# A change to a kernel

A Trainium2 kernel in raw Bass. Each change is traced through the code before it is run; then its result is given, and at the end why.

## The inputs

From the reference program:

~~~python
kernel_name = 'mk_metaformer_d4_conv_nhwc256_r4_afb31f'
~~~

The reference program's inputs, by name, type and shape:

~~~text
x: float32 [16, 16, 16, 64]
L0_conv_w1: float32 [64]
L0_conv_b1: float32 [1]
L0_conv_w2: float32 [64]
L0_conv_b2: float32 [1]
L0_conv_w3: float32 [64]
L0_conv_b3: float32 [1]
L0_ffn_attention_mask: float32 [8, 1, 1, 1024]
L0_ffn_wr: float32 [64, 1]
L0_ffn_br: float32 [1]
L0_ffn_w1: float32 [64, 256]
L0_ffn_b1: float32 [256]
L0_ffn_w2: float32 [256, 64]
L0_ffn_b2: float32 [64]
L1_conv_om_kernel: float32 [3, 3, 64, 27]
L1_conv_om_bias: float32 [27]
L1_conv_kernel: float32 [576, 64]
L1_conv_bias: float32 [64]
L1_ffn_gate_w: float32 [64, 8]
L1_ffn_gate_b: float32 [8]
L1_ffn_W1: float32 [8, 64, 128]
L1_ffn_b1: float32 [8, 128]
L1_ffn_W2: float32 [8, 128, 64]
L1_ffn_b2: float32 [8, 64]
L2_conv_W: float32 [64, 64]
L2_ffn_router_w: float32 [8, 64]
L2_ffn_w1: float32 [8, 64, 64]
L2_ffn_b1: float32 [8, 64]
L2_ffn_w2: float32 [8, 64, 64]
L2_ffn_b2: float32 [8, 64]
L3_conv_w: float32 [64, 64, 3, 3]
L3_conv_b: float32 [64]
L3_conv_u1: complex64 [64, 1, 1, 1]
L3_conv_u2: complex64 [1, 64, 1, 1]
L3_conv_u3: complex64 [1, 1, 3, 1]
L3_ffn_Wr: float32 [64, 8]
L3_ffn_br: float32 [8]
L3_ffn_ln_g: float32 [8, 64]
L3_ffn_ln_b: float32 [8, 64]
L3_ffn_W1: float32 [8, 64, 256]
L3_ffn_b1: float32 [8, 256]
L3_ffn_W2: float32 [8, 256, 64]
L3_ffn_b2: float32 [8, 64]
~~~

## The kernel

This version passes the check below. Parts that the changes do not touch are left out, as marked.

~~~python
from contextlib import ExitStack
import concourse.bass as bass
from concourse import mybir
F32 = mybir.dt.float32
F32R = mybir.dt.float32r
BF16 = mybir.dt.bfloat16
I32 = mybir.dt.int32
ALU = mybir.AluOpType
ACT = mybir.ActivationFunctionType
AX = mybir.AxisListType
P = 128
C = 64
# ... lines 13 to 16 left out
E = 8
NB = 8
# ... lines 19 to 30 left out
PAIRS = E // 2
# ... lines 32 to 35 left out
CREDIT = 2
# ... lines 37 to 49 left out
def metaformer(nc, a, out):
    ctx = ExitStack()
    with ctx:
# ... lines 53 to 56 left out
        banks = ctx.enter_context(nc.psum_tensor("banks", [P, 8, 512], F32))
        bank = [banks[:, i, :] for i in range(8)]
# ... lines 59 to 86 left out
        before = sb("before", [P, 2, PIX])
# ... lines 88 to 128 left out
        cwide_rows = sb("cwide", [P, PAIRS * BLK])
# ... lines 130 to 146 left out
        S = view(scratch, 0, (3, 2, BLK))
# ... lines 148 to 156 left out
        b2 = {3: sb("b2_3", [P, PAIRS]), 5: sb("b2_5", [P, PAIRS]), 7: sb("b2_7", [P, PAIRS])}
# ... lines 158 to 174 left out
        select = sb("select", [2 * E, PAIRS, P], F32R)
        cwide = cwide_rows[:].rearrange("p (j n) -> p j n", j=PAIRS)
# ... lines 177 to 226 left out
        vec_step = sem("vec_step")
# ... lines 228 to 249 left out
        block_done = sem("block_done")
# ... lines 251 to 261 left out
        y_ready = sem("y_ready")
# ... lines 263 to 271 left out
        wide_copied = sem("wide_copied")
# ... lines 273 to 298 left out
        tval_ready = sem("tval_ready")
# ... lines 300 to 371 left out
        def _(sp):
# ... lines 373 to 384 left out
            with sp.Fori(0, NB) as b:
                sp.wait_ge(block_done, b + (7 * NB + 1 + CREDIT))
# ... lines 387 to 637 left out
        def _(act):
# ... lines 639 to 652 left out
            def prep_router(b, s, u):
                act.wait_ge(v_turned, b + (NB * s + 1 + CREDIT))
# ... lines 655 to 854 left out
            def wide_out(p, j):
                act.wait_ge(wide_psum, p + 1)
                act.wait_ge(pair_used, p + 1)
                act.activation(cwide[:, j, :], bank[4][:, :], ACT.Copy).then_inc(wide_copied, 1)
# ... lines 859 to 867 left out
            def expert_stage(i, s, s_next, wrap):
                units = units_of(s)
                for u in range(2):
                    m = i * 2 + (MOE0[s] + u)
                    p = i * (2 * PAIRS) + (PAIR0[s] + u * PAIRS)
# ... lines 873 to 942 left out
        def _(pe):
            pe.sem_inc(v_turned, CREDIT)
# ... lines 945 to 1049 left out
            def gate_stage(i, s, s_next, wrap):
                for u in range(2):
                    b = i * 2 + u
                    (slot1 if u == 0 else slot3)(i + STEP0[s], bank[7])
                    if u == 0 or not wrap:
                        pe.wait_ge(vt_ready, b + 2)
                        pe.wait_ge(block_done, b + 2)
# ... lines 1057 to 1061 left out
            def topk_stage(i, s, s_next, wrap):
                for u in range(2):
                    b = i * 2 + u
                    pe.wait_ge(vt_ready, b + (NB * s + 1))
                    pe.wait_ge(block_done, b + (NB * s + 1))
# ... lines 1067 to 1071 left out
                    pe.wait_ge(h_ready, i * 4 + (2 * u + 2 + CREDIT))
# ... lines 1073 to 1076 left out
                    pe.wait_ge(block_done, b + (NB * s + CREDIT))
# ... lines 1078 to 1159 left out
            def deform_stage(i, s, s_next, wrap):
                for u in range(2):
# ... lines 1162 to 1182 left out
                    pe.wait_ge(block_done, b + (NB * s + CREDIT))
# ... lines 1184 to 1266 left out
            def second(i, u, s, q):
# ... lines 1268 to 1270 left out
                p = i * (2 * PAIRS) + (PAIR0[s] + u * PAIRS + j)
                opens = q == 0 or pair_of(s, units[q - 1][0]) != j
                closes = q + 1 == len(units) or pair_of(s, units[q + 1][0]) != j
                pe.wait_ge(h_ready, i * (2 * per) + (CHUNK0[s] + u * per + unit[-1] + 1 + CREDIT))
                if opens:
                    pe.wait_ge(pair_used, p + (PAIR_CREDIT - 1))
                for c in unit:
                    w = weight_of(s, c)
                    h = c % 2
                    y = bank[2 + j % 2][:, :] if s == 5 else bank[2 + j % 2][h * C:(h + 1) * C, :]
                    ins = pe.matmul(y, W2[s][:, w, :], hid[:, c % 4, :], start=opens, stop=closes, skip_group_check=True)
                    ins.then_inc(l2_done, 1)
            def turn_cw(m, p, u, at):
                pe.wait_ge(cw_ready, m + 1)
                pe.wait_ge(wide_copied, p + 1)
                for t in range(NT):
                    ins = pe.transpose(at[0:2 * E, t * P:(t + 1) * P], cw[u][:, t, :].bitcast(F32), ident[:])
                ins.then_inc(cw_turned, 1)
            def widen(m, p, j):
                if j == 0:
                    pe.wait_ge(cwt_ready, m + 1)
                else:
                    pe.wait_ge(wide_copied, p + 1)
                pe.matmul(bank[4][:, :], select[:, j, :], cwT[:], start=True, stop=True).then_inc(wide_psum, 1)
            def turn_back(b, m, s, u):
                pe.wait_ge(sum_ready, m + 1)
                pe.wait_ge(block_done, b + (NB * s + CREDIT))
                for t in range(NT):
                    ins = pe.matmul(bank[5][:, t * C:(t + 1) * C], summed[u][:, t * P:(t + 1) * P], fold[:],
                                    start=True, stop=True)
                ins.then_inc(out_psum, 1)
            def expert_early(s):
                if s == 7:
                    pe.wait_ge(xt_ready, 1)
                    pe.wait_ge(split_ready, SPLITS[s] - 3)
                else:
                    pe.wait_ge(vt_ready, NB * s + 1)
                first(0, 0, s, units_of(s)[0])
                pe.wait_ge(vt_ready, NB * s + 1)
                logits(MOE0[s], s, 0)
            def expert_start(s):
                if s == 3:
                    first(0, 0, s, (1,))
                    return
                if s == 5:
                    last_bias()
                if s == 7:
                    pe.wait_ge(split_ready, SPLITS[s])
                turn_cw(MOE0[s], PAIR0[s], 0, bank[4])
            def expert_stage(i, s, s_next, wrap):
                units = units_of(s)
                for u in range(2):
                    b = i * 2 + u
                    m = b + MOE0[s]
                    p = i * (2 * PAIRS) + (PAIR0[s] + u * PAIRS)
                    more = u == 0 or not wrap
                    for q, unit in enumerate(units):
                        j = pair_of(s, unit[0])
                        if q == 0 or pair_of(s, units[q - 1][0]) != j:
                            widen(m, p + j, j)
                        if q + 1 < len(units):
                            first(i, u, s, units[q + 1])
                        if q == 0 and more:
                            pe.wait_ge(vt_ready, b + (NB * s + 2))
                            pe.wait_ge(lg_ready, m + 1)
                            logits(m + 1, s, 1 - u)
                        second(i, u, s, q)
                        if s in STEP0 and q == 0:
                            if not more:
                                pe.wait_ge(vt_ready, NB * (s + 1) + 1)
                            (slot1 if u == 0 else slot3)(i + STEP0[s], bank[6])
                        if s in STEP0 and u == 0 and q == 2:
                            slot2(i + STEP0[s], bank[6])
                        if s == 7 and q == 5:
                            prep_ahead(turn_v, i, u, s, s_next, wrap)
                    if s in STEP0:
                        pe.wait_ge(ch_act, i * 3 + (3 * STEP0[s] + (4 if u == 0 else 5)))
                    if s != 7 and not (s == 3 and u == 1 and wrap):
                        prep_ahead(turn_v, i, u, s, s_next, wrap)
                    prep_ahead(turn_xn, i, u, s, s_next, wrap)
                    if more:
                        turn_cw(m + 1, p + PAIRS, 1 - u, bank[4])
                        if s == 7:
# ... lines 1354 to 1368 stand in the diff
                        ins = pe.matmul(bank[2 * u + m][:, h * PIX:(h + 1) * PIX], VM[u][image[m], h * P:(h + 1) * P],
# ... lines 1370 to 1378 stand in the diff
                for u in range(2):
                    b = i * 2 + u
                    if u == 0 or not wrap:
# ... lines 1382 to 1388 stand in the diff
                    for j in range(2):
                        for m in range(2):
                            ins = pe.matmul(bank[4 + u][m * C:(m + 1) * C, 0:PIX], tval[u][:, 2 * m + j, :],
                                            sim[u][:, m, j * PIX:(j + 1) * PIX], start=(j == 0), stop=(j == 1),
                                            skip_group_check=True)
                    ins.then_inc(ya_psum, 1)
                    if u == 1 and wrap:
                        expert_early(s_next)
                    prep_ahead(prep, i, u, s, s_next, wrap)
                    pe.wait_ge(ya_ready, b + 1)
                    for h in range(2):
                        ins = pe.transpose(bank[4 + u][:, PIX + h * P:PIX + (h + 1) * P], ya[:, h * P:(h + 1) * P], ident[:])
                    ins.then_inc(y_ready, 1)
            def convolve(b, u):
                pe.wait_ge(vt_ready, b + (6 * NB + 1))
                pe.wait_ge(yt_ready, b + (NB - 1))
                for k in range(TAPS):
                    ins = pe.matmul(bank[4 + u][:, :], Ki_cols[:, k, :, :].rearrange("p j o -> p (j o)"),
                                    window(u, slice(0, 2), k), start=(k == 0), stop=(k == TAPS - 1))
                ins.then_inc(y_ready, 1)
            def conv_stage(i, s, s_next, wrap):
                for u in range(2):
                    b = i * 2 + u
                    if u == 0 or not wrap:
                        convolve(b + 1, 1 - u)
                    else:
                        expert_early(s_next)
                    prep_ahead(prep, i, u, s, s_next, wrap)
                    pe.wait_ge(yt_ready, b + (NB + 1))
                    pe.wait_ge(block_done, b + (NB * s + 1))
                    pe.matmul(bank[2 + u][:, PIX:PIX + 1], ones[0:C, 0:P], ones[0:C, 0:1], start=True, stop=True)
                    for t in range(NT):
                        ins = pe.matmul(bank[2 + u][:, t * C:(t + 1) * C], ct[:, t * P:(t + 1) * P], fold[:],
                                        start=True, stop=True)
                    ins.then_inc(y_turned, 1)
            prep(0, 0, 0)
            sigma_start()
            for s, stage in enumerate((gate_stage, topk_stage, deform_stage, expert_stage, attention_stage,
                                       expert_stage, conv_stage, expert_stage)):
                if s:
                    pe.wait_ge(block_done, NB * s + CREDIT)
                if s == 2:
                    deform_start(s)
                elif s in MOE:
                    expert_start(s)
                elif s == 0:
                    gate_start(s)
                elif s == 1:
                    pe.wait_ge(set_vec, 2)
                    prep(1, s, 1)
                trips(pe, s, stage)
        @block.vector
        def _(vec):
            steps = [0]
            def mark(ins):
                steps[0] += 1
                ins.then_inc(vec_step, 1)
            def settle():
                vec.wait_ge(vec_step, steps[0])
            def link(ins):
                mark(ins)
                settle()
            def rewind():
                if steps[0]:
                    settle()
                vec.sem_clear(vec_step)
                steps[0] = 0
            vec.sem_inc(block_done, CREDIT)
            vec.sem_inc(h_ready, CREDIT)
            vec.sem_inc(pair_used, PAIR_CREDIT)
            vec.sem_inc(wide_copied, 1)
            vec.sem_inc(s_ready, 3)
            def kernel_columns():
                vec.wait_ge(set_pe, 1)
                mark(vec.tensor_copy(Ki[:, 0:8, :].rearrange("i k o -> i (k o)"), bank[0][0:C, :]))
                mark(vec.tensor_copy(Ki[:, 8, :], bank[1][0:C, 0:C]))
                settle()
                vec.nop().then_inc(set_vec, 1)
            def gate_weights():
                vec.wait_ge(gate_loaded, 16 * (len(gate_loads[0]) + len(gate_loads[C])))
# ... lines 1469 to 1546 left out
            def prep_split(b, s, u):
# ... lines 1548 to 1557 left out
            def ahead(part, i, u, s, s_next, wrap):
                if u == 0 and s_next < 8:
                    b, s2 = i * 2 + 2 - wrap, s_next
                elif u == 1 and not wrap:
                    b, s2 = i * 2 + 3, s
                elif s_next in EARLY:
                    b, s2 = 1, s_next
                else:
                    return
                if part is prep_stats:
                    part(b, s2)
                else:
                    part(b, s2, u)
            def split_behind(i, u, s, s_next, wrap):
                if u == 0:
                    prep_split(i * 2 + 1, s, 1)
                elif wrap:
                    prep_split(0, s_next, 0)
                else:
                    prep_split(i * 2 + 2, s, 0)
            def xblock(b):
                return X[:, bass.ds(b * NT, NT), :]
            def gate_stage(i, s, s_next, wrap):
                for u in range(2):
# ... lines 1582 to 1599 left out
                    ahead(prep_stats, i, u, s, s_next, wrap)
# ... lines 1601 to 1614 left out
                    ins.then_inc(block_done, 1)
                    vec.wait_ge(block_done, b + (1 + CREDIT))
                    ahead(prep_norm, i, u, s, s_next, wrap)
                    rewind()
            def topk_stage(i, s, s_next, wrap):
                for u in range(2):
                    b = i * 2 + u
                    ahead(prep_stats, i, u, s, s_next, wrap)
# ... lines 1623 to 1639 left out
                    ahead(prep_norm, i, u, s, s_next, wrap)
# ... lines 1641 to 1644 left out
                    vec.tensor_tensor(xblock(b), XV[:], tmp[:], ALU.add).then_inc(block_done, 1)
                    rewind()
                    vec.wait_ge(block_done, b + (NB * s + 1 + CREDIT))
# ... lines 1648 to 1687 left out
            def deform_start(s):
# ... lines 1689 to 1692 left out
                prep_split(1, s, 1)
# ... lines 1694 to 1699 left out
            def deform_stage(i, s, s_next, wrap):
                for u in range(2):
# ... lines 1702 to 1704 left out
                    ahead = (i * 2 + 2 - wrap, s_next, 0) if u == 0 else (i * 2 + 3 - wrap, s_next, 1)
# ... lines 1706 to 1709 left out
                    prep_stats(*ahead[0:2])
# ... lines 1711 to 1715 left out
                    prep_norm(*ahead)
# ... lines 1717 to 1720 left out
                    prep_split(*ahead)
# ... lines 1722 to 1736 left out
                    vec.tensor_tensor(xblock(b), xblock(b), bank[1][:, PIX:2 * PIX].rearrange("p (t c) -> p t c", t=NT),
                                      ALU.add).then_inc(block_done, 1)
                    if more:
                        product(10)
                    rewind()
                    vec.wait_ge(block_done, b + (NB * s + 1 + CREDIT))
            def wide(ap):
                return ap.rearrange("p (t o) -> p t o", o=1).to_broadcast([P, NT, E])
            def choose(m, s):
                vec.wait_ge(logits_ready, m + 1)
                raw = bank[7][:, 0:NT * E].rearrange("p (t e) -> p t e", t=NT)
                if s != 5:
                    link(vec.tensor_tensor(sc[:], raw, bg[s][:].rearrange("p (o e) -> p o e", o=1).to_broadcast([P, NT, E]),
                                           ALU.add))
                    raw = sc[:]
                link(vec.tensor_reduce(mx[:], raw, AX.X, ALU.max))
                link(vec.tensor_tensor(lg[:], raw, wide(mx[:]), ALU.subtract))
                if s == 3:
                    vec.nop().then_inc(lg_ready, 1)
                link(vec.scalar_tensor_tensor(sc[:], lg[:], 0.0, prio[:], ALU.is_equal, ALU.mult))
                link(vec.tensor_reduce(mx[:], sc[:], AX.X, ALU.max))
                link(vec.tensor_tensor(oh1[:], sc[:], wide(mx[:]), ALU.is_equal))
                link(vec.scalar_tensor_tensor(l2[:], oh1[:], -1e30, lg[:], ALU.mult, ALU.add))
                link(vec.tensor_reduce(m2[:], l2[:], AX.X, ALU.max))
                if s != 3:
                    vec.nop().then_inc(lg_ready, 1)
                link(vec.tensor_tensor(oh2[:], l2[:], wide(m2[:]), ALU.is_equal))
                link(vec.tensor_tensor(sc[:], oh2[:], prio[:], ALU.mult))
                link(vec.tensor_reduce(mx[:], sc[:], AX.X, ALU.max))
                link(vec.tensor_tensor(oh2[:], sc[:], wide(mx[:]), ALU.is_equal))
            def weigh(m, s, u):
                vec.wait_ge(ex_ready, m + 1)
                if s == 3:
                    mark(vec.tensor_reduce(zz[:], ex[:], AX.X, ALU.add))
                    link(vec.tensor_tensor(oh1[:], oh1[:], oh2[:], ALU.add))
                    mark(vec.reciprocal(zz[:], zz[:]))
                    link(vec.tensor_tensor(oh1[:], oh1[:], ex[:], ALU.mult))
                else:
                    mark(vec.tensor_scalar(zz[:], ex2[:], 1.0, None, ALU.add))
                    link(vec.tensor_tensor(oh2[:], oh2[:], wide(ex2[:]), ALU.mult))
                    mark(vec.reciprocal(zz[:], zz[:]))
                    link(vec.tensor_tensor(oh1[:], oh1[:], oh2[:], ALU.add))
                link(vec.tensor_tensor(cwf[:], oh1[:], wide(zz[:]), ALU.mult))
                link(vec.tensor_copy(cw[u][:, :, 0:E], cwf[:]))
                vec.tensor_tensor(cw[u][:, :, E:2 * E], cwf[:], cw[u][:, :, 0:E].bitcast(F32), ALU.subtract).then_inc(cw_ready, 1)
            def weight(i, j, s, u):
                per = MOE[s]
                last = max(c for c in range(per) if pair_of(s, c) == j)
                p = i * (2 * PAIRS) + (PAIR0[s] + u * PAIRS + j)
                vec.wait_ge(l2_done, i * (2 * per) + (CHUNK0[s] + u * per + last + 1 + 4))
                vec.wait_ge(wide_copied, p + 2)
                vec.scalar_tensor_tensor(weighted[:] if j else summed[u][:], bank[2 + j % 2][:, :], b2[s][:, j:j + 1],
                                         cwide[:, j, :], ALU.add, ALU.mult).then_inc(pair_used, 1)
                if j:
                    vec.wait_ge(pair_used, p + (PAIR_CREDIT + 1))
                    add = vec.tensor_tensor(summed[u][:], summed[u][:], weighted[:], ALU.add)
                    if j < PAIRS - 1:
                        link(add)
                    else:
                        add.then_inc(sum_ready, 1)
            def expert_start(s):
                if s == 5:
                    last_bias()
                if s != 3:
                    weigh(MOE0[s], s, 0)
                rewind()
            def expert_stage(i, s, s_next, wrap):
                for u in range(2):
                    b = i * 2 + u
                    m = b + MOE0[s]
                    more = u == 0 or not wrap
                    ahead(prep_stats, i, u, s, s_next, wrap)
                    if more:
                        choose(m + 1, s)
                    weight(i, 0, s, u)
                    if s == 5:
                        link(vec.tensor_tensor(xblock(b), xblock(b), V[u][:], ALU.add))
                    ahead(prep_values, i, u, s, s_next, wrap)
                    if more and s != 3:
                        weigh(m + 1, s, 1 - u)
                    weight(i, 1, s, u)
                    ahead(prep_token, i, u, s, s_next, wrap)
                    weight(i, 2, s, u)
                    if more and s == 3:
# ... lines 1821 to 1826 stand in the diff
                    vec.tensor_tensor(xblock(b), xblock(b), bank[5][:, 0:NT * C].rearrange("p (t c) -> p t c", t=NT),
# ... lines 1828 to 1843 stand in the diff
            def attention_stage(i, s, s_next, wrap):
                for u in range(2):
# ... lines 1846 to 1855 stand in the diff
                                           inv2[u][:].rearrange("p (h m o) -> p h m o", m=2, o=1).to_broadcast([P, 2, 2, C]), ALU.mult))
                    vec.tensor_tensor(xblock(b), xblock(b), tmp[:], ALU.add).then_inc(block_done, 1)
                    ahead(prep_split, i, u, s, s_next, wrap)
                    rewind()
                    vec.wait_ge(block_done, b + (NB * s + 1 + CREDIT))
            def conv_stage(i, s, s_next, wrap):
                for u in range(2):
                    b = i * 2 + u
                    vec.wait_ge(y_ready, b + (NB + 1))
                    vec.wait_ge(sig_ready, 1)
                    vec.tensor_scalar(ct[:], bank[4 + u][:, :], invsig[:, 0:1], c6b[:, 0:1], ALU.mult, ALU.add).then_inc(yt_ready, 1)
                    ahead(prep_stats, i, u, s, s_next, wrap)
# ... lines 1868 to 1877 stand in the diff
            prep_stats(0, 0)
            prep_norm(0, 0, 0)
            kernel_columns()
            gate_weights()
            prep_split(0, 0, 0)
            rewind()
            for s, stage in enumerate((gate_stage, topk_stage, deform_stage, expert_stage, attention_stage,
                                       expert_stage, conv_stage, expert_stage)):
                if s == 2:
                    deform_start(s)
                elif s in MOE:
                    expert_start(s)
                else:
                    if s == 1:
                        later_weights()
                    if s == 0:
                        vec.wait_ge(x1_loaded, 16)
                    if s < 2:
                        prep_stats(1, s)
                        if s == 0:
                            constants()
                        prep_norm(1, s, 1)
                        rewind()
                trips(vec, s, stage)
_SPLIT = {"L3_conv_u1": "u1", "L3_conv_u2": "u2", "L3_conv_u3": "u3"}
_UNUSED = ("L0_ffn_attention_mask",)
def kernel(**inputs):
    import numpy as _np
    import concourse.bacc as _bacc
    from concourse import mybir as _mybir
    from concourse.bass_utils import run_bass_kernel_spmd as _run
    nc = _bacc.Bacc("TRN2", target_bir_lowering=False, num_devices=1)
    arrays, args = {}, {}
    for name, value in inputs.items():
        if name in _UNUSED:
            continue
        v = _np.ascontiguousarray(value)
        if name in _SPLIT:
            name = _SPLIT[name]
            v = v.reshape(-1).view(_np.float32).reshape(-1, 2)
        arrays[f"in_{name}"] = v
        args[name] = nc.dram_tensor(f"in_{name}", v.shape, _mybir.dt.from_np(v.dtype), kind="ExternalInput").ap()
    out = nc.dram_tensor("out_0", inputs["x"].shape, _mybir.dt.float32, kind="ExternalOutput").ap()
    metaformer(nc, args, out)
    r = _run(nc, [arrays], core_ids=[0])
    return r.results[0]["out_0"]
~~~

## The check

Each version is built for the chip and then run in the instruction-level simulator with its race detector on. The run must end, and the outputs must be finite and agree with the reference within bounds. A version can fail by a data race, a semaphore race, a deadlock, NaN or inf, wrong values, a read of memory that it has not written, or a refusal by the build. The simulator fills memory that was never written with NaN and refuses most reads of bytes that still belong to an earlier tile.

## Change 1, to the kernel above

~~~diff
--- before.py
+++ after.py
@@ -1354,15 +1354,14 @@
                             pe.wait_ge(xt_ready, b + 2)
                         first(i, u + 1, s, units[0])
                     elif s == 3:
-                        attention_products(0)
+                        attention_products(0, (wide_copied, p + (PAIRS + 1)))
                     elif s == 5:
                         pe.wait_ge(wide_copied, p + (PAIRS + 1))
                         convolve(0, 0)
                     turn_back(b, m, s, u)
                     if s == 3 and not more:
-                        pe.wait_ge(tval_ready, 1)
                         turn_v(1, s_next, 1)
-            def attention_products(u):
+            def attention_products(u, free):
                 image = [slice(m * C, (m + 1) * C) for m in range(2)]
                 for h in range(2):
                     for m in range(2):
@@ -1370,9 +1369,10 @@
                                         VM[u][image[m], :], start=True, stop=True)
                         if h:
                             ins.then_inc(e_psum, 1)
+                pe.wait_ge(*free)
                 for h in range(2):
                     for m in range(2):
-                        ins = pe.matmul(bank[7 if m == 0 else 6][:, 256 + h * C:256 + (h + 1) * C],
+                        ins = pe.matmul(bank[7 if m == 0 else 4 + u][:, 256 + h * C:256 + (h + 1) * C],
                                         VM[u][image[m], h * P:(h + 1) * P], We[image[m], :], start=True, stop=True)
                 ins.then_inc(t_psum, 1)
             def attention_stage(i, s, s_next, wrap):
@@ -1382,7 +1382,7 @@
                         pe.wait_ge(vt_ready, b + (NB * s + 2))
                         pe.wait_ge(tval_ready, b + 1)
                         pe.wait_ge(relu_ready, i * 4 + (2 * u + 2))
-                        attention_products(1 - u)
+                        attention_products(1 - u, (block_done, b + (NB * s + CREDIT)))
                     pe.wait_ge(block_done, b + (NB * s + 1))
                     pe.wait_ge(sim_ready, b + 1)
                     pe.wait_ge(tval_ready, b + 1)
@@ -1821,6 +1821,7 @@
                         weigh(m + 1, s, 1 - u)
                     weight(i, 3, s, u)
                     if s == 3 and not more:
+                        attention_norms(0)
                         attention_values(0, 0)
                     ahead(prep_split, i, u, s, s_next, wrap)
                     vec.wait_ge(out_psum, m + 1)
@@ -1828,16 +1829,17 @@
                                       ALU.add).then_inc(block_done, 1)
                     rewind()
                     vec.wait_ge(block_done, b + (NB * s + 1 + CREDIT))
-            def attention_values(b, u):
+            def attention_norms(u):
                 link(vec.tensor_tensor(tmp[:], V[u][:], V[u][:], ALU.mult))
                 link(vec.tensor_reduce(ssq[:], tmp[:], AX.X, ALU.add))
                 link(vec.tensor_scalar(ssq[:], ssq[:], 1e-12, None, ALU.max))
                 link(vec.reciprocal(inv2[u][:], ssq[:]))
+            def attention_values(b, u):
                 vec.wait_ge(t_psum, b + 1)
                 for m in range(2):
                     inv = inv2[u][:].rearrange("p (h m o) -> p h m o", m=2, o=1)[:, :, m].to_broadcast([P, 2, C])
                     ins = vec.tensor_tensor(tval[u][:, 2 * m:2 * m + 2, :],
-                                            bank[7 if m == 0 else 6][:, 256:256 + P].rearrange("p (t c) -> p t c", t=2), inv, ALU.mult)
+                                            bank[7 if m == 0 else 4 + u][:, 256:256 + P].rearrange("p (t c) -> p t c", t=2), inv, ALU.mult)
                 ins.then_inc(tval_ready, 1)
             def scale_of(u):
                 return inv2[u][:].rearrange("p (t o) -> p t o", o=1).to_broadcast([P, NT, C])
@@ -1846,10 +1848,12 @@
                     b = i * 2 + u
                     ahead(prep_stats, i, u, s, s_next, wrap)
                     if u == 0 or not wrap:
-                        attention_values(b + 1, 1 - u)
+                        attention_norms(1 - u)
                     else:
                         choose(MOE0[s_next], s_next)
                     ahead(prep_norm, i, u, s, s_next, wrap)
+                    if u == 0 or not wrap:
+                        attention_values(b + 1, 1 - u)
                     vec.wait_ge(y_ready, b + 1)
                     turned = bank[4 + u][:, PIX:2 * PIX].rearrange("p (h m c) -> p h m c", h=2, m=2)
                     link(vec.tensor_tensor(tmp[:].rearrange("p (m h) c -> p h m c", m=2), turned,
@@ -1868,10 +1872,10 @@
                     if u == 1 and wrap:
                         choose(MOE0[s_next], s_next)
                     ahead(prep_norm, i, u, s, s_next, wrap)
+                    ahead(prep_split, i, u, s, s_next, wrap)
                     vec.wait_ge(y_turned, b + (NB + 1))
                     vec.tensor_tensor(xblock(b), xblock(b), bank[2 + u][:, 0:PIX].rearrange("p (t c) -> p t c", t=NT),
                                       ALU.add).then_inc(block_done, 1)
-                    ahead(prep_split, i, u, s, s_next, wrap)
                     rewind()
                     vec.wait_ge(block_done, b + (NB * s + 1 + CREDIT))
             vec.wait_ge(x0_loaded, 16)
~~~

### Trace

1. Hunks in order.
 - PE `expert_stage`, s == 3: passes `(wide_copied, p + (PAIRS + 1))` and drops `pe.wait_ge(tval_ready, 1)` before `turn_v(1, s_next, 1)`.
 - `attention_products(u, free)`: adds a wait between its two halves; the m = 1 product moves from bank 6 to bank `4 + u`, columns 256:384.
 - PE `attention_stage`: passes `(block_done, b + (NB * s + CREDIT))`.
 - Vector `expert_stage`: calls `attention_norms(0)` then `attention_values(0, 0)`.
 - The old function is split in two; the values half reads bank `4 + u`.
 - Vector `attention_stage`: norms, then `prep_norm`, then values.
 - Vector `conv_stage`: `prep_split` moves ahead of the `y_turned` wait.

2. Is bank 4 free at the expert call? The branch is the `elif` of `if more`, so it runs for u = 1 with wrap. Bank 4 holds the transposed cw and the `widen` outputs, which ACT reads in `act.activation(cwide[:, j, :], bank[4][:, :], ACT.Copy).then_inc(wide_copied, 1)`. `wide_copied` starts at 1 through `vec.sem_inc(wide_copied, 1)`. When the block's four pairs p to p + 3 are copied it stands at 1 + p + 4 = p + 5, and the new wait asks p + PAIRS + 1 = p + 5. Earlier reads of the turned cw come before `cwt_ready`, for which `widen` with j = 0 waited. Bank 4 has no open reader here.

3. Can that wait stall? ACT's copy needs `wide_psum` and `pair_used`. All four `widen` calls are earlier on PE. Vector reaches `attention_values(0, 0)` only after `weight(i, 3, s, u)`, which itself waits `wide_copied` at p + 3 + 2 = p + 5. Vector therefore supplies every `pair_used` before it waits on `t_psum`. There is no cycle. `turn_back` comes after the products on PE, and `out_psum` is awaited after the values on Vector, so those orders agree.

4. The removed `tval_ready` wait. It kept `turn_v(1, ...)` from running before Vector had read the old t banks, 7 and 6. Those reads are now in banks 7 and 4. The `turn_v` body is left out, so its bank cannot be read off. Slots in `expert_stage` write `bank[6]`, logits use `bank[7]`, `turn_back` bank 5 and `second` banks 2 and 3. These uses fit a turn bank of 6, but that is only an inference. `turn_v(1)` concerns block 1 and V[1], while `attention_norms(0)` reads V[0].

5. After the expert stage, does PE overwrite bank 4 before Vector has read t? The first attention write to bank 4 is ya, columns 0:256, after `pe.wait_ge(tval_ready, b + 1)`, that is 1 at b = 0. `tval_ready` is incremented by the second multiply, the one reading bank `4 + u`. The first multiply, from bank 7, precedes it on the same in-order engine. The later PE write to bank 7 in the attention stage also follows `pe.wait_ge(tval_ready, b + 1)`.

6. Attention calls by hand, NB = 8, s = 4, CREDIT = 2.
 - b = 0: products(1) write bank 5 and wait for `block_done` 34. That is the end of stage 3, whose last add read bank 5 columns 0:256.
 - b = 3 (u = 1): products(0) write bank 4 and wait for 37, which means blocks 0 to 2 are done. Block 2 used bank 4 for ya and the turned y. Vector read it in a linked operation before the add that increments `block_done`; ACT's read came before `ya_ready`, which PE awaited.
 - b = 6: products(1) write bank 5 and wait for 40, so block 5 is done. At b = 7 with wrap there is no call.
 Each count means exactly the former occupant of that bank.

7. Bank conflicts inside a block: at b = 3 Vector reads t from banks 7 and 4 while PE writes ya and y into bank 5, and ACT reads bank 5. The skill's PSUM page forbids two engines in one bank and quadrant at once; these are different banks. At b = 4 ya goes to bank 4 only after `tval_ready` 5, which the values for block 4 raised.

8. Do the accumulation bits survive? The skill's PSUM page says a first matmul clears bits over the whole bank in its quadrants. The t matmuls are single groups with start and stop. The ya group at bank `4 + u` opens with j = 0 for m = 0 on partitions 0 to 63 and m = 1 on 64 to 127, then adds j = 1. No t matmul into that bank falls between them, since products(1 - u) target the other bank and are issued earlier. Clearing bits leaves the data, so t or y columns are unharmed.

9. Could the new `block_done` wait deadlock? PE at block b waits for block b − 1. Vector's block b − 1 needs `t_psum` b + 1, issued by PE in block b − 1 (the expert stage issued t_psum 1), and `y_ready` b, also from PE in block b − 1. The e half, which increments `e_psum`, is ahead of the wait, so ACT's relu work still starts early.

10. Norms and values apart. `inv2[1 - u]` is linked inside norms, and values reads it after `prep_norm`. In `ahead`, at u = 0 the next block goes to parity 0, and at u = 1 to parity 1, so V[1 - u] is not the target. Norms sits between `prep_stats` and `prep_norm`, where the whole old function sat, so `tmp` and `ssq` are clobbered at the same point.

11. One implied order vanishes: PE's `prep` for the next block was held behind Vector's t reads because `prep_norm` followed them. Now `prep` may run while Vector reads banks 7 and `4 + (1 - u)`. This harms only if `prep` writes bank 7 or that bank; its lines are left out. `prep` needing tval would also have to go through PE lines before `ya_psum`, and those wait only for tval of block b, already made. In the wrap trip at u = 1, `expert_early` writes logits in bank 7 after `tval_ready` b + 1, so that path is closed.

12. `prep_split` in conv. PE issues `prep_ahead(prep, ...)` before its `yt_ready` wait and the y_turned matmuls, so a split that waits for PE's turn can be served before `y_turned`. `ct` has already raised `yt_ready`. Split buffers of parity u: `convolve(b, u)` finished before `y_ready` b + 9, which Vector awaited; `convolve(b + 1, 1 - u)` uses the other window. At wrap, `expert_early(7)` waits for a split made at u = 0, earlier on Vector. The body of `prep_split` is left out; nothing printed makes a cycle.

13. Operands: Vector's multiply has one PSUM input, bank 7 or bank `4 + u`, as 128 columns viewed [2, 64], and the SBUF output `tval`. PE writes 64 fp32 columns at 256 or 320, inside one bank. Both are legal.

14. Weighing: every printed count meets its former occupant exactly, and no cycle was found. The riskiest new access is t in bank `4 + u`, closed by `pe.wait_ge(*free)` before it and `pe.wait_ge(tval_ready, b + 1)` after it. The remaining doubt is which bank the left-out `prep` and `turn_v` use, for steps 4 and 11; a write there to bank 7 would be a race. The forecast is a pass.

Verdict before the run: it passes the check (chance of passing: 80 in 100).

### Result

The version passed the check. It also gave the right result on a Trainium2 chip.

## Why change 1 passed

A near version failed with a data race:

~~~text
PsumBankConflict: PSUM bank conflict (core 0): PE WRITE(banks) and the earlier DVE READ(banks) both use PSUM bank 4, partitions 0-31, and nothing orders them: the earlier instruction is DVE instruction #1264 and engine PE is only synchronized with DVE instructions through #1263.
Prior Instruction I-7877 : DVE TensorTensor wait:S[y_ready]>=R[DVE_tmp_7874] out=[dt.float32@tmp_set:[[256, 128], [64, 2], [128, 2], [1, 64]]] in=[dt.float32@banks_set+2304:[[4096, 128], [1, 256]], dt.float32@inv20_set:[[4, 128], [1, 4], [0, 64]]] op=AluOpType.mult  update:S[vec_step]++1
[cut]
~~~

From that version to this one:

~~~diff
--- before.py
+++ after.py
@@ -1383,5 +1383,5 @@
                         pe.wait_ge(tval_ready, b + 1)
                         pe.wait_ge(relu_ready, i * 4 + (2 * u + 2))
-                        attention_products(1 - u, (block_done, b + (NB * s + 1)))
+                        attention_products(1 - u, (block_done, b + (NB * s + CREDIT)))
                     pe.wait_ge(block_done, b + (NB * s + 1))
                     pe.wait_ge(sim_ready, b + 1)
~~~

The easiest place to break is the reuse of bank `4 + (1 - u)` in the attention stage. Block b - 1 leaves its turned y in columns 256:512 of that bank. While trip b runs, `attention_products(1 - u, ...)` writes the m = 1 product into columns 256:384.

`block_done` starts at 2 (`vec.sem_inc(block_done, CREDIT)`) and each finished block adds one. With NB = 8 and s = 4, the count 32 + b + 2 therefore means that blocks 0 to b - 1 of the stage are done. The wait `(block_done, b + (NB * s + CREDIT))` asks for exactly that, and `pe.wait_ge(*free)` applies it before the t matmuls. Vector's linked read of `turned` precedes the add that raises the count.

The near version asked for one less. At b = 3, for example, it asked for 36, which leaves block 2 open. Of the other waits printed before that call, `tval_ready` at b + 1 is raised by Vector just before it reads `turned`. That fits "only synchronized with DVE instructions through #1263". The reader, #1264, waits on `y_ready`, uses `inv20_set` and reads `banks_set+2304`, which is bank 4 column 256 (4 * 512 + 256). The message, cut here, does not show the PE instruction; it is likely the m = 1 t matmul. The conflict rule comes from the message and agrees with the skill's PSUM page.

The trace in hindsight. The forecast was right. Step 6 decided it: its counts 34, 37 and 40 recount exactly, and the near version shows that one less races. Step 5 covers the first reuse of bank 4 through `tval_ready`. Steps 4, 11 and 12 rested partly on left-out lines: the bodies of `turn_v`, `prep` and `prep_split`. Steps 6 and 7 also took ACT's reads from unprinted code. The pass settles the open doubt over `prep` and `turn_v` as far as the check goes: no conflict arose from dropping the `tval_ready` wait or from splitting norms from values.

To carry over. When a matmul output moves into a PSUM bank that another block still uses, count, with the semaphore's starting credit, which block's last read the guarding wait proves; one less leaves that reader unordered.
